# A change to a kernel

A Trainium2 kernel in raw Bass. Each change is traced through the code before it is run; then its result is given, and at the end why.

## The inputs

From the reference program:

~~~python
kernel_name = 'mk_adj_preln_d2_adj_512_28f7ba'
~~~

The reference program's inputs, by name, type and shape:

~~~text
x: float32 [128, 128, 512]
adj: float32 [128, 128]
L0_gnn_b: float32 [128]
L1_gnn_Wq: float32 [512, 512]
L1_gnn_bq: float32 [512]
L1_gnn_Wk: float32 [512, 512]
L1_gnn_bk: float32 [512]
L1_gnn_Wv: float32 [512, 512]
L1_gnn_bv: float32 [512]
~~~

## The kernel

This version passes the check below. Parts that the changes do not touch are left out, as marked.

~~~python
from contextlib import ExitStack
import numpy as np
import concourse.bass as bass
from concourse import mybir
ALU = mybir.AluOpType
ACT = mybir.ActivationFunctionType
F32 = mybir.dt.float32
F16 = mybir.dt.float16
U32 = mybir.dt.uint32
AX = mybir.AxisListType
P = 128
H, HD = 8, 64
GROUP = 4
RING = 8
X_RING, Y_RING = 10, 4
H_SCALE = 2.0 ** 11
W_SCALE = 2.0 ** 14
P_SCALE = 2.0 ** -21
BIAS_SHARE = 2.0 ** -8
EXP_BITS = 0x7F800000
UP_BITS = float((2 * 127 + 14) << 23)
PEAK_FLOOR = 2.0 ** -32
LOAD_AHEAD, MOMENTS_AHEAD, NORM_AHEAD, TURN_AHEAD, PREP_AHEAD = 7, 6, 5, 5, 2
ATTN_BEHIND, OUT_BEHIND, STORE_BEHIND = 5, 6, 7
V_BEHIND, V_OUT_BEHIND, Y_BEHIND, BV_BEHIND = 5, 6, 6, 4
HT_GROUPS = 3
FIRST_PART = 2
WARM_PRODUCTS = (32, 40, 20)
def graph_layers(nc, x, adj, b0, wq, bq, wk, bk, wv, bv, out):
    B, N, D = x.shape
    assert N == P and D == H * HD and B % (2 * GROUP) == 0 and ATTN_BEHIND % 2 == 1
    KC = D // P
    VW = HD + 1
    VP = HD + 2
    with ExitStack() as ctx:
        def sb(name, shape, dt=F32):
            return ctx.enter_context(nc.sbuf_tensor(name, shape, dt))
        def ps(name, shape, dt=F32):
            return ctx.enter_context(nc.psum_tensor(name, shape, dt))
        def sem(name):
            return ctx.enter_context(nc.semaphore(name))
# ... lines 42 to 46 left out
        w_raw = sb("w_raw", [P, 3, KC, D])
        w16 = sb("w16", [P, 3, 2, KC, D], F16)
        bias_rows = sb("bias_rows", [2 * KC + 1, P])
        bias_cols = sb("bias_cols", [P, 2 * KC + 1])
        bv_rows = sb("bv_rows", [P, D])
        peak = sb("peak", [P, 4])
        peak_all = sb("peak_all", [P, 4])
        pow2 = sb("pow2", [P, 4])
        up = sb("up", [P, 4])
        down = sb("down", [P, 4])
        undo = sb("undo", [P, 3])
        redo = sb("redo", [P, 3])
        score_scale = sb("score_scale", [P, 1])
        peak_floor = sb("peak_floor", [P, 4])
        bqk_peak = sb("bqk_peak", [P, 2])
        w_peak = sb("w_peak", [P, 4])
        q_peaks = sb("q_peaks", [P, KC])
        bqk_up = sb("bqk_up", [P, 2, KC])
        minus_half = sb("minus_half", [P, 1])
        eps = sb("eps", [P, 1])
        plus_minus = sb("plus_minus", [P, 2])
        x_in = sb("x_in", [P, X_RING, D])
        x1 = sb("x1", [P, RING, D])
        y = sb("y", [P, Y_RING, D])
        stats = sb("stats", [P, 2, 6])
        mean_var = sb("mean_var", [P, 2, 2])
        var_eps = sb("var_eps", [P, 2, 1])
        inv_std = sb("inv_std", [P, 2, 1])
        h_mul = sb("h_mul", [P, 2, 2])
# ... lines 76 to 88 left out
        probsT = sb("probsT", [P, 2, 2, H, P], F16)
        scaled_sum = sb("scaled_sum", [P, 2, H // 2])
        out_scale = sb("out_scale", [P, GROUP, 2, H // 2])
        proj = ps("proj", [P, 4, 512])
        O_HIGH, AV_BANK = 2, 3
        sc = ps("sc", [P, 4, 512])
        QK_BANKS = (1, 0)
        o_low = proj[:, 1:O_HIGH + 1, 0:H // 2 * VW].rearrange("p t (h e) -> p t h e", e=VW)
        o_late = sc[:, 0:2, 0:H // 2 * VW].rearrange("p t (h e) -> p t h e", e=VW)
        o_last = sc[:, 2:4, 0:H // 2 * VW].rearrange("p t (h e) -> p t h e", e=VW)
        FIRST_BANKS = (proj[:, AV_BANK, :], sc[:, 0, :], sc[:, 1, :], sc[:, 2, :], sc[:, 3, :], proj[:, AV_BANK, :], proj[:, O_HIGH, :])
        FIRST_FREE = (0, 0, 0, 0, 0, 1, 0)
        TURN_BANKS = (proj[:, 0, :], proj[:, 1, :], sc[:, 3, :], sc[:, 1, :])
        BIAS_BANK = sc[:, 2, 0:2 * KC + 1]
        peak_rows = proj[:, O_HIGH, :].rearrange("p (i n) -> p i n", n=P)
        x_loaded = [sem(f"x_loaded{i}") for i in range(X_RING)]
        y_stored = [sem(f"y_stored{i}") for i in range(Y_RING)]
        adj_loaded, bv_loaded, bias_loaded = sem("adj_loaded"), sem("bv_loaded"), sem("bias_loaded")
        bias_turned, bias_cols_done = sem("bias_turned"), sem("bias_cols_done")
        w_loaded = [sem(f"w_loaded{j}") for j in range(3)]
        q_loaded = [sem(f"q_loaded{c}") for c in range(KC)]
        ident_step, pool_const = sem("ident_step"), sem("pool_const")
        peak_done, peak_rows_ready, peak_all_done, scale_step, scale_done = (
            sem("peak_done"), sem("peak_rows_ready"), sem("peak_all_done"), sem("scale_step"), sem("scale_done"))
        floor_done, q_peaks_done = sem("floor_done"), sem("q_peaks_done")
        w_peak_done, down_done, undo_done, redo_done, bias_done, score_scale_done = (
            sem("w_peak_done"), sem("down_done"), sem("undo_done"), sem("redo_done"), sem("bias_done"), sem("score_scale_done"))
        mask_done, adjT_ready, heads_done, rests_done = sem("mask_done"), sem("adjT_ready"), sem("heads_done"), sem("rests_done")
        bn_done, mv_done, norm_step, norm_done = sem("bn_done"), sem("mv_done"), sem("norm_step"), sem("norm_done")
        h32_done, h_head_done, h_rest_done = sem("h32_done"), sem("h_head_done"), sem("h_rest_done")
        turned, ident16_done = sem("turned"), sem("ident16_done")
        hT_first = [sem(f"hT_first{i}") for i in range(GROUP)]
        hT_done = [sem(f"hT_done{i}") for i in range(GROUP)]
        a_ready, a_evac = sem("a_ready"), sem("a_evac")
# ... lines 123 to 132 left out
        def wait(eng, s, count):
            if not isinstance(count, int) or count > 0:
                eng.wait_ge(s, count)
        def in_range(base, k):
            return not isinstance(base, int) or 0 <= base + k < B
        def qk_place(k, u, part):
            return qkT[:, k // GROUP % 2, part, u // KC, u % KC, :, :].rearrange("p g n -> p (g n)")
        MATRICES = (3, 0, 1, 2)
        BY_SCALAR = (B - 6, B - 5, B - 4, B - 3, B - 2)
        bqk = bias_cols[:, 0:2 * KC].rearrange("p (j c) -> p j c", c=KC)
        b0_col = bias_cols[:, 2 * KC:2 * KC + 1]
        HEAD_ORDER = tuple(range(0, H, 2)) + tuple(range(1, H, 2))
        def wait_transposed(eng, k):
            if k < GROUP:
                eng.wait_ge(hT_first[k], 1)
            else:
                eng.wait_ge(hT_done[k % GROUP], 4 * (k - k % GROUP))
        def adjacency_bank(m):
            return FIRST_BANKS[m] if m < len(FIRST_BANKS) else proj[:, AV_BANK, :]
        def v_bank(m):
            return proj[:, QK_BANKS[1] if m >= B - V_BEHIND and m % 2 else AV_BANK, :]
        def last_heads(half):
            return slice(H // 2 * half, H // 2 * half + H // 2)
        def probs_bank(half):
            return proj[:, AV_BANK if half == 0 else QK_BANKS[1], :].bitcast(F16)
        def score_banks(m):
            return sc[:, 2 * (m % 2):2 * (m % 2) + 2, :]
        def masked(m):
            return score_banks(m).rearrange("p t (h n) -> p (t h) n", n=P)
        def last16(part):
            return h16[:, part, :, :].rearrange("p t (h n) -> p (t h) n", n=P)
        def lastT(part):
            return h16[:, GROUP // 2 + part, :, :].rearrange("p t (h n) -> p (t h) n", n=P)
        def half_place(k, u, part, e):
            c = 2 * (u % KC) + e
            return qkT[:, k // GROUP % 2, part, c // KC, c % KC, u // KC * 2:u // KC * 2 + 2, :].rearrange("p g n -> p (g n)")
        def half_pair(k, u, part):
            c = 2 * (u % KC)
            return qkT[:, k // GROUP % 2, part, c // KC, c % KC:c % KC + 2, u // KC * 2:u // KC * 2 + 2, :].rearrange("p c g n -> p c (g n)")
        def o_view(m):
            return o_late if m in (B - 4, B - 2) else o_last if m == B - 1 else o_low
        def group_T(k):
            return hT[:, k // GROUP % HT_GROUPS, :, :, k % GROUP, :].rearrange("p s c n -> p (s c) n")
# ... lines 176 to 178 left out
            def load(base, k):
                if in_range(base, k):
                    wait(sp, xc_done, base + k - X_RING + 1)
                    sp.dma_start(x_in[:, k % X_RING, :], x[base + k, :, :]).then_inc(x_loaded[k % X_RING], 16)
            def store(base, k):
                if in_range(base, k):
                    sp.wait_ge(y_done, base + k + 1)
                    sp.dma_start(out[base + k, :, :], y[:, (base + k) % Y_RING, :]).then_inc(y_stored[(base + k) % Y_RING], 16)
# ... lines 187 to 199 left out
            def transpose(base, k):
                if in_range(base, k):
                    m = base + k
                    sp.wait_ge(h_rest_done, m + 1)
                    wait(sp, qk_ready, 2 * (m - m % GROUP - (HT_GROUPS - 1) * GROUP))
                    wait(sp, v_ready, m + 1 - HT_GROUPS * GROUP)
                    sp.dma_start_transpose(
                        group_T(k),
                        h16[:, k % 4, :, :].rearrange("p s n -> p (s n)")).then_inc(hT_done[k % GROUP], 16)
# ... lines 209 to 214 left out
            def slot(base, k):
                if k + LOAD_AHEAD >= X_RING:
                    load(base, k + LOAD_AHEAD)
                transpose(base, k + TURN_AHEAD)
                store(base, k - STORE_BEHIND)
                transpose_probs(base, k - ATTN_BEHIND if k < B - 2 else k - ATTN_BEHIND + 1)
                if k == B - 3:
                    transpose_probs(base, k - ATTN_BEHIND + 1)
# ... lines 223 to 226 left out
            def store_summed(i):
                m = BY_SCALAR[i]
                sp.wait_ge(y_summed, i + 1)
                sp.dma_start(out[m, :, :], y[:, m % Y_RING, :]).then_inc(y_stored[m % Y_RING], 16)
            def store_last():
                sp.wait_ge(y_done, B - len(BY_SCALAR))
                sp.dma_start(out[B - 1, :, :], y[:, (B - 1) % Y_RING, :]).then_inc(y_stored[(B - 1) % Y_RING], 16)
# ... lines 234 to 241 left out
            store_last()
            store_summed(4)
            for k in range(Y_RING):
                sp.wait_ge(y_stored[k], 16 * (B // Y_RING))
        @block.gpsimd
        def _(pool):
            pool.memset(ident[:, :], 0.0).then_inc(ident_step, 1)
            pool.memset(minus_half[:, :], -0.5).then_inc(pool_const, 1)
            pool.memset(eps[:, :], 1e-5).then_inc(pool_const, 1)
            pool.memset(plus_minus[:, 0:1], H_SCALE).then_inc(pool_const, 1)
            pool.memset(plus_minus[:, 1:2], -H_SCALE).then_inc(pool_const, 1)
            pool.memset(peak_floor[:, 2:4], PEAK_FLOOR).then_inc(floor_done, 1)
            pool.wait_ge(ident_step, 1)
            pool.affine_select(out=ident[:, :], in_=ident[:, :], compare_op=ALU.not_equal, fill=1.0, base=0,
                               pattern=[[-1, P]], channel_multiplier=1).then_inc(ident_step, 1)
            pool.wait_ge(pool_const, 4)
            def norm_scales(base, k):
                if in_range(base, k):
                    r = k % 2
                    m = base + k
                    pool.wait_ge(mv_done, m + 1)
                    pool.tensor_tensor(var_eps[:, r, :], mean_var[:, r, 1:2], eps[:, :], ALU.add).then_inc(norm_step, 1)
                    pool.wait_ge(norm_step, 3 * m + 1)
                    pool.tensor_tensor(inv_std[:, r, :], var_eps[:, r, :], minus_half[:, :],
                                       ALU.pow).then_inc(norm_step, 1)
                    pool.wait_ge(norm_step, 3 * m + 2)
                    wait(pool, h_head_done, m - 1)
                    wait(pool, h32_done, m - 1)
                    pool.tensor_tensor(h_mul[:, r, :], inv_std[:, r, :].to_broadcast([P, 2]), plus_minus[:, :],
                                       ALU.mult).then_inc(norm_step, 1)
                    pool.wait_ge(norm_step, 3 * m + 3)
                    pool.tensor_tensor(h_add[:, r, :], mean_var[:, r, 0:1], h_mul[:, r, 1:2],
                                       ALU.mult).then_inc(norm_done, 1)
            def rest(base, k):
                if in_range(base, k):
                    pool.wait_ge(h32_done, base + k + 1)
                    pool.wait_ge(h_head_done, base + k + 1)
                    if in_range(base, k - 4):
                        pool.wait_ge(a_ready, base + k - 3)
                        wait_transposed(pool, base + k - 4)
                    pool.tensor_tensor(h16[:, k % 4, 1, :], h32[:, k % 2, :], h16[:, k % 4, 0, :],
                                       ALU.subtract).then_inc(h_rest_done, 1)
            def add_bv(base, k):
                if in_range(base, k):
                    m = base + k
                    pool.wait_ge(xc_done, m + 1)
                    pool.tensor_tensor(x1[:, k % RING, :], x1[:, k % RING, :], bv_rows[:, :], ALU.add).then_inc(x1_done, 1)
            def qk_rest(base, k, u):
                if in_range(base, k):
                    count = 2 * (base + k) + u % 2 + 1
                    pool.wait_ge(qk_evac, count)
                    pool.wait_ge(qk_head_done, count)
                    pool.tensor_tensor(qk_place(k, u, 1), qk32[:, u % 2, :], qk_place(k, u, 0),
                                       ALU.subtract).then_inc(qk_rest_done, 1)
# ... lines 296 to 300 left out
                                   ALU.subtract).then_inc(qk_rest_done, 1)
            def probs_rest(base, k):
                if in_range(base, k):
                    pool.wait_ge(probs_head_done, base + k + 1)
                    pool.wait_ge(probs_done, base + k + 1)
                    pool.tensor_tensor(probs16[:, k % 2, 1, :, :], probs[:, :, :], probs16[:, k % 2, 0, :, :],
                                       ALU.subtract).then_inc(probs_rest_done, 1)
            norm_scales(0, 0)
            norm_scales(0, 1)
            rest(0, 0)
            norm_scales(0, 2)
            rest(0, 1)
            norm_scales(0, 3)
            rest(0, 2)
            rest(0, 3)
            norm_scales(0, 4)
            norm_scales(0, 5)
            pool.wait_ge(bv_loaded, 16)
            assert (NORM_AHEAD, MOMENTS_AHEAD) == (5, 6)
            def early_slot(base, k):
                u = 2 * (k % GROUP)
                qk_rest(base, k, u)
                if k == 0:
                    rest(base, 4)
                elif k == 1:
                    norm_scales(base, 7)
                else:
                    rest(base, k + NORM_AHEAD)
                qk_rest(base, k, u + 1)
                if k == 0:
                    rest(base, 5)
                    norm_scales(base, 6)
                elif k == 1:
                    rest(base, 6)
                else:
                    norm_scales(base, k + MOMENTS_AHEAD)
                add_bv(base, k - BV_BEHIND)
            def slot(base, k):
                u = 2 * (k % GROUP)
                rest(base, k + NORM_AHEAD)
                qk_rest(base, k, u)
                norm_scales(base, k + MOMENTS_AHEAD)
                probs_rest(base, k - ATTN_BEHIND)
                qk_rest(base, k, u + 1)
                add_bv(base, k - BV_BEHIND)
# ... lines 346 to 362 left out
            def add_x1(i):
                m = BY_SCALAR[i]
                pool.wait_ge(x1_done, m + 1)
                pool.wait_ge(y_scaled, i + 1)
                pool.tensor_tensor(y[:, m % Y_RING, :], y[:, m % Y_RING, :], x1[:, m % RING, :], ALU.add).then_inc(y_summed, 1)
# ... lines 368 to 385 left out
        def _(act):
            def normalise(base, k):
                if in_range(base, k):
                    m = base + k
                    act.wait_ge(norm_done, m + 1)
                    wait(act, h_rest_done, m - 1)
                    if in_range(base, k - 4):
                        act.wait_ge(a_ready, m - 3)
                        wait_transposed(act, base + k - 4)
                    args = dict(scale=h_mul[:, k % 2, 0:1], bias=h_add[:, k % 2, :])
                    nc.scalar.activation(h32[:, k % 2, :], x_in[:, k % X_RING, :], ACT.Relu, **args).then_inc(h32_done, 1)
                    nc.scalar.activation(h16[:, k % 4, 0, :], x_in[:, k % X_RING, :], ACT.Relu, **args).then_inc(h_head_done, 1)
            def qk_out(base, k, u):
                if in_range(base, k):
                    count = 2 * (base + k) + u % 2 + 1
                    if isinstance(base, int) and base == 0 and k % GROUP % 2 == 0 and k < GROUP:
                        act.wait_ge(bias_done, u // KC + 1)
                    act.wait_ge(qk_ready, count)
                    place = proj[:, QK_BANKS[u % 2], :]
                    bias = bqk_up[:, u // KC, u % KC:u % KC + 1]
                    nc.scalar.activation(qk_place(k, u, 0), place, ACT.Identity, scale=P_SCALE, bias=bias).then_inc(qk_head_done, 1)
                    wait(act, qk_rest_done, count - 2)
                    nc.scalar.activation(qk32[:, u % 2, :], place, ACT.Identity, scale=P_SCALE, bias=bias).then_inc(qk_evac, 1)
            def qk_out_half(k, u):
# ... lines 410 to 417 left out
                for e in range(2):
                    last = nc.scalar.activation(qk32[:, u % 2, 2 * P * e:2 * P * e + 2 * P], proj[:, QK_BANKS[u % 2], 2 * P * e:2 * P * e + 2 * P],
                                                ACT.Identity, scale=P_SCALE, bias=bqk_up[:, c // KC, c % KC + e:c % KC + e + 1])
                last.then_inc(qk_evac, 1)
# ... lines 422 to 444 left out
            def add_c(base, k):
                if in_range(base, k):
# ... lines 447 to 449 left out
                    nc.scalar.activation(x1[:, k % RING, :], x_in[:, k % X_RING, :], ACT.Identity, bias=c_col[:, k % RING, :]).then_inc(xc_done, 1)
            def w_head(j, batch, parts=range(KC)):
                act.wait_ge(scale_done, batch + 1)
                for c in parts:
                    nc.scalar.activation(w16[:, j, 0, c, :], w_raw[:, j, c, :], ACT.Identity, scale=up[:, j:j + 1]).then_inc(heads_done, 1)
            act.dma_start(bias_rows[0:KC, :], bq.rearrange("(c p) -> c p", p=P)).then_inc(bias_loaded, 16)
            act.dma_start(bias_rows[KC:2 * KC, :], bk.rearrange("(c p) -> c p", p=P)).then_inc(bias_loaded, 16)
            act.dma_start(bias_rows[2 * KC:2 * KC + 1, :], b0.rearrange("(c p) -> c p", p=P)).then_inc(bias_loaded, 16)
            normalise(0, 0)
            act.wait_ge(scale_done, 1)
            act.wait_ge(adjT_ready, 1)
            nc.scalar.activation(adjT[:, 0, :], proj[:, AV_BANK, 0:P], ACT.Identity, scale=up[:, 3:4]).then_inc(heads_done, 1)
            def turn_out(k):
                act.wait_ge(turned, k + 1)
                nc.scalar.activation(group_T(k), TURN_BANKS[k].bitcast(F16).rearrange("p (c n) -> p c n", n=P),
                                     ACT.Copy).then_inc(hT_first[k], 1)
            for k in range(1, GROUP):
                normalise(0, k)
            w_head(0, 1)
            turn_out(2)
            act.wait_ge(bias_cols_done, 1)
            def early_slot(base, k):
                u = 2 * (k % GROUP)
                qk_out(base, k, u)
                if k == 0:
                    normalise(base, 4)
                elif k == 1:
                    normalise(base, 5)
                    w_head(1, 2, (2, 3))
                else:
                    normalise(base, k + NORM_AHEAD)
                qk_out(base, k, u + 1)
                if k == 0:
                    w_head(1, 2, (0, 1))
                elif k == 1:
                    normalise(base, 6)
                else:
                    for i in range(2 * k - 4, min(2 * k - 2, ATTN_BEHIND)):
                        c_of(base, i)
                        add_c(base, i)
            def slot(base, k):
                u = 2 * (k % GROUP)
                v_head(base, k - V_OUT_BEHIND)
                c_of(base, k)
                normalise(base, k + NORM_AHEAD)
                qk_out(base, k, u)
                exps(base, k - ATTN_BEHIND)
                qk_out(base, k, u + 1)
                add_c(base, k)
# ... lines 499 to 549 left out
        def _(dve):
            def stats_of(base, k):
                if in_range(base, k):
                    m = base + k
                    dve.wait_ge(x_loaded[k % X_RING], 16 * (m // X_RING) + 16)
                    nc.vector.bn_stats(stats[:, k % 2, :], x_in[:, k % X_RING, :]).then_inc(bn_done, 1)
            def moments_wait(base, k):
                if in_range(base, k):
                    dve.wait_ge(bn_done, base + k + 1)
                    wait(dve, norm_done, base + k - 1)
            def moments_of(base, k):
                if in_range(base, k):
                    nc.vector.bn_aggr(mean_var[:, k % 2, :], stats[:, k % 2, :]).then_inc(mv_done, 1)
            def adjacency_out(base, k):
                if in_range(base, k):
                    m = base + k
                    dve.wait_ge(a_ready, m + 1)
                    wait(dve, c_done, m - RING + 1)
                    rows = adjacency_bank(m)
                    nc.vector.tensor_reduce(a_max[:, k % RING, :], rows, AX.X, ALU.max).then_inc(a_evac, 1)
            def v_rest(base, k):
                if in_range(base, k):
                    dve.wait_ge(v_head_done, base + k + 1)
                    nc.vector.scalar_tensor_tensor(
                        v16[:, 1, k % GROUP, :, 0:HD],
                        v_bank(base + k).rearrange("p (h d) -> p h d", d=HD), P_SCALE,
                        v16[:, 0, k % GROUP, :, 0:HD], ALU.mult, ALU.subtract).then_inc(v_evac, 1)
            def softmax_masked(base, k):
                if in_range(base, k):
# ... lines 579 to 581 left out
                    nc.vector.scalar_tensor_tensor(masked(m), masked(m),
                                                   score_scale[:, :], mask8[:, :].unsqueeze(1).to_broadcast([P, H, P]),
                                                   ALU.mult, ALU.add).then_inc(masked_done, 1)
                    dve.wait_ge(masked_done, m + 1)
                    nc.vector.tensor_reduce(row_max[:, :], masked(m), AX.X, ALU.max).then_inc(max_done, 1)
            def softmax_shift(base, k):
                if in_range(base, k):
# ... lines 589 to 593 left out
            def out_scale_of(m, count):
# ... lines 595 to 599 left out
                nc.vector.tensor_scalar(scaled_sum[:, :, :], o_view(m)[:, :, :, HD], redo[:, 2:3], None,
                                        ALU.mult).then_inc(sum_done, 1)
                dve.wait_ge(sum_done, count)
                nc.vector.reciprocal(out_scale[:, m % GROUP, :, :], scaled_sum[:, :, :]).then_inc(out_scale_done, 1)
            def attention_out(base, k, count=None):
                if in_range(base, k):
                    m = base + k
# ... lines 607 to 618 left out
            def last_softmax(half):
# ... lines 620 to 622 left out
                nc.vector.scalar_tensor_tensor(masked(B - 1)[:, heads, :], masked(B - 1)[:, heads, :],
                                               score_scale[:, :], mask8[:, :].unsqueeze(1).to_broadcast([P, H // 2, P]),
                                               ALU.mult, ALU.add).then_inc(masked_done, 1)
                dve.wait_ge(masked_done, B + half)
                nc.vector.tensor_reduce(row_max[:, heads], masked(B - 1)[:, heads, :], AX.X, ALU.max).then_inc(max_done, 1)
                dve.wait_ge(max_done, B + half)
                dve.wait_ge(probs_done, B - 2)
# ... lines 630 to 640 left out
            def last_out(half, count):
# ... lines 642 to 645 left out
                nc.vector.tensor_scalar(scaled_sum[:, half, :], o_view(m)[:, half, :, HD], redo[:, 2:3], None,
                                        ALU.mult).then_inc(sum_done, 1)
                dve.wait_ge(sum_done, count)
                nc.vector.reciprocal(out_scale[:, m % GROUP, half, :], scaled_sum[:, half, :]).then_inc(out_scale_done, 1)
# ... lines 650 to 657 left out
                if half == 1:
                    last.then_inc(y_done, 1)
            def moments(k):
                stats_of(0, k)
                moments_wait(0, k)
                moments_of(0, k)
            def peak_of(j, parts):
                nc.vector.tensor_reduce(w_peak[:, j:j + 1], parts, AX.X, ALU.max, apply_absolute_value=True).then_inc(w_peak_done, 1)
            def floored(j, i):
                dve.wait_ge(w_peak_done, i + 1)
                nc.vector.scalar_tensor_tensor(peak[:, j:j + 1], peak_floor[:, j:j + 1], BIAS_SHARE, w_peak[:, j:j + 1],
                                               ALU.mult, ALU.max).then_inc(peak_done, 1)
            def w_peak_of(j, i):
                dve.wait_ge(w_loaded[j], 16)
                peak_of(j, w_raw[:, j, :, :].rearrange("p c n -> p (c n)"))
                floored(j, i)
            def scales_of(i):
                c = slice(MATRICES[i], MATRICES[i] + 1)
                dve.wait_ge(peak_rows_ready, i + 1)
                nc.vector.tensor_reduce(peak_all[:, c], peak_rows[:, i, :], AX.X, ALU.max).then_inc(peak_all_done, 1)
                dve.wait_ge(peak_all_done, i + 1)
                nc.vector.tensor_scalar(pow2[:, c].bitcast(U32), peak_all[:, c].bitcast(U32), EXP_BITS, None,
                                        ALU.bitwise_and).then_inc(scale_step, 1)
                dve.wait_ge(scale_step, i + 1)
                nc.vector.tensor_scalar(up[:, c].bitcast(U32), pow2[:, c].bitcast(U32), -1.0, UP_BITS,
                                        ALU.mult, ALU.add).then_inc(scale_done, 1)
                nc.vector.tensor_scalar(down[:, c], pow2[:, c], 1.0 / (W_SCALE * H_SCALE), None, ALU.mult).then_inc(down_done, 1)
            def projection_scales(j, i):
                dve.wait_ge(down_done, i + 1)
                nc.vector.tensor_scalar(undo[:, j:j + 1], down[:, j:j + 1], 1.0 / P_SCALE, None, ALU.mult).then_inc(undo_done, 1)
                dve.wait_ge(scale_done, i + 1)
                nc.vector.tensor_scalar(redo[:, j:j + 1], up[:, j:j + 1], H_SCALE * P_SCALE, None, ALU.mult).then_inc(redo_done, 1)
                if j < 2:
                    dve.wait_ge(redo_done, i)
                    nc.vector.tensor_scalar(bqk_up[:, j, :], bqk[:, j, :], redo[:, j:j + 1], None, ALU.mult).then_inc(bias_done, 1)
            def w_rest(j, i, parts=range(KC)):
                for c in parts:
                    dve.wait_ge(heads_done, 2 + KC * (i - 1) + c)
                    nc.vector.scalar_tensor_tensor(w16[:, j, 1, c, :], w_raw[:, j, c, :], up[:, j:j + 1],
                                                          w16[:, j, 0, c, :], ALU.mult, ALU.subtract).then_inc(rests_done, 1)
            def q_peak_of(c):
                dve.wait_ge(q_loaded[c], 16)
                nc.vector.tensor_reduce(q_peaks[:, c:c + 1], w_raw[:, 0, c, :], AX.X, ALU.max,
                                        apply_absolute_value=True).then_inc(q_peaks_done, 1)
            nc.vector.memset(v16[:, 0, :, :, HD:VW].rearrange("p g h e -> p (g h) e"), 1.0).then_inc(mask_done, 1)
            dve.wait_ge(ident_step, 2)
            nc.vector.tensor_copy(ident16[:, :], ident[:, :]).then_inc(ident16_done, 1)
            moments(0)
            dve.wait_ge(adj_loaded, 16)
            dve.wait_ge(floor_done, 1)
            peak_of(3, adj_sb[:, :])
            floored(3, 0)
            moments(1)
            scales_of(0)
            stats_of(0, 2)
            dve.wait_ge(bias_turned, 1)
            nc.vector.tensor_copy(bias_cols[:, :], BIAS_BANK).then_inc(bias_cols_done, 1)
            dve.wait_ge(bias_cols_done, 1)
            nc.vector.tensor_reduce(bqk_peak[:, :], bqk, AX.X, ALU.max, apply_absolute_value=True).then_inc(w_peak_done, 1)
            dve.wait_ge(w_peak_done, 2)
            nc.vector.tensor_scalar(peak_floor[:, 0:2], bqk_peak[:, :], PEAK_FLOOR, None, ALU.max).then_inc(floor_done, 1)
            dve.wait_ge(scale_done, 1)
            dve.wait_ge(heads_done, 1)
            nc.vector.scalar_tensor_tensor(adjT[:, 1, :], proj[:, AV_BANK, 0:P], up[:, 3:4], adjT[:, 0, :],
                                           ALU.mult, ALU.subtract).then_inc(rests_done, 1)
            moments_wait(0, 2)
            moments_of(0, 2)
            moments(3)
            q_peak_of(0)
            q_peak_of(1)
            q_peak_of(2)
            q_peak_of(3)
            dve.wait_ge(q_peaks_done, KC)
            dve.wait_ge(floor_done, 2)
            peak_of(0, q_peaks[:, :])
            floored(0, 2)
            def turn_out(k):
                dve.wait_ge(turned, k + 1)
                nc.vector.tensor_copy(group_T(k), TURN_BANKS[k].bitcast(F16).rearrange("p (c n) -> p c n", n=P)).then_inc(hT_first[k], 1)
            turn_out(0)
            scales_of(1)
            projection_scales(0, 1)
            turn_out(1)
            w_rest(0, 1, (0, 1))
            w_rest(0, 1, (2, 3))
            turn_out(3)
            w_peak_of(1, 3)
            moments(4)
            moments(5)
            adjacency_out(0, 0)
            scales_of(2)
            projection_scales(1, 2)
            w_rest(1, 2)
            moments(6)
            moments(7)
            adjacency_out(0, 1)
            dve.wait_ge(undo_done, 2)
            nc.vector.tensor_tensor(score_scale[:, :], undo[:, 0:1], undo[:, 1:2], ALU.mult).then_inc(score_scale_done, 1)
            dve.wait_ge(score_scale_done, 1)
            def slot(base, k):
                v_rest(base, k - V_OUT_BEHIND)
                softmax_masked(base, k - ATTN_BEHIND)
                if k % 2:
                    softmax_shift(base, k - ATTN_BEHIND)
                if k > ATTN_BEHIND - 2:
                    adjacency_out(base, k + PREP_AHEAD)
                if k % 2 == 0:
                    softmax_shift(base, k - ATTN_BEHIND)
                if k > 2:
                    stats_of(base, k + MOMENTS_AHEAD)
                    moments_wait(base, k + MOMENTS_AHEAD)
                    moments_of(base, k + MOMENTS_AHEAD)
                attention_out(base, k - Y_BEHIND)
            def softmax(k):
                softmax_masked(0, k)
                softmax_shift(0, k)
            for k in range(B - GROUP):
                if k == 2:
                    moments(k + MOMENTS_AHEAD)
                    w_peak_of(2, 4)
                if 0 < k < ATTN_BEHIND:
                    adjacency_out(0, k + 1)
                slot(0, k)
                if k == 3:
                    scales_of(3)
                    projection_scales(2, 3)
                    for c in range(KC):
                        nc.vector.tensor_scalar(w16[:, 2, 0, c, :], w_raw[:, 2, c, :], up[:, 2:3], None, ALU.mult).then_inc(heads_done, 1)
                    w_rest(2, 3)
                    dve.wait_ge(redo_done, 3)
                if k == 4:
                    nc.vector.tensor_scalar(mask8[:, :], adj_sb[:, :], 0.0, -8e9, ALU.is_equal, ALU.mult).then_inc(mask_done, 1)
                    dve.wait_ge(mask_done, 2)
            v_rest(0, B - 10)
# ... lines 792 to 824 left out
            last_out(1, B + 1)
        @block.tensor
        def _(pe):
            PAIRS = ((0, 0), (0, 1), (1, 0))
            def adjacency(base, k):
                if in_range(base, k):
                    pe.wait_ge(h_rest_done, base + k + 1)
                    m = base + k
                    wait(pe, a_evac, FIRST_FREE[m] if m < len(FIRST_FREE) else m)
                    wait(pe, v_evac, m - V_BEHIND - PREP_AHEAD)
                    if m == len(FIRST_BANKS) - 1:
                        pe.wait_ge(peak_all_done, len(MATRICES))
                    for i, (s, t) in enumerate(PAIRS):
                        last = nc.tensor.matmul(adjacency_bank(k), adjT[:, s, :], h16[:, k % 4, t, :],
                                                start=(i == 0), stop=(i == 2))
                    last.then_inc(a_ready, 1)
            def qk_chunk(base, k, u):
                if in_range(base, k):
                    if u == 0:
                        for i in range(GROUP):
                            wait_transposed(pe, base + k + i)
                    wait(pe, qk_evac, 2 * (base + k) - 1 + u % 2)
                    if u % 2 == 0:
                        wait(pe, y_low_done, base + k - Y_BEHIND)
                    j, col = u // KC, u % KC
                    for c in range(KC):
                        if k < GROUP and col <= 1:
                            pe.wait_ge(rests_done, 2 + j * KC + c)
                        for i, (s, t) in enumerate(PAIRS):
                            last = nc.tensor.matmul(proj[:, QK_BANKS[u % 2], :], w16[:, j, s, c, col * P:(col + 1) * P],
                                                    hT[:, k // GROUP % HT_GROUPS, t, c, :, :].rearrange("p g n -> p (g n)"),
                                                    start=(c == 0 and i == 0), stop=(c == KC - 1 and i == 2))
                    last.then_inc(qk_ready, 1)
            def qk_half(k, u):
                if u % KC == 0:
                    for i in range(2):
                        wait_transposed(pe, B - GROUP + u // KC * 2 + i)
                pe.wait_ge(qk_evac, 2 * k - 1 + u % 2)
                if u % 2 == 0:
                    pe.wait_ge(y_low_done, k - Y_BEHIND)
                for e in range(2):
                    j, col = (2 * (u % KC) + e) // KC, (2 * (u % KC) + e) % KC
                    for c in range(KC):
                        for i, (s, t) in enumerate(PAIRS):
                            last = nc.tensor.matmul(proj[:, QK_BANKS[u % 2], 2 * P * e:2 * P * e + 2 * P], w16[:, j, s, c, col * P:(col + 1) * P],
                                                    hT[:, k // GROUP % HT_GROUPS, t, c, u // KC * 2:u // KC * 2 + 2, :].rearrange("p g n -> p (g n)"),
                                                    start=(c == 0 and i == 0), stop=(c == KC - 1 and i == 2))
                last.then_inc(qk_ready, 1)
            def v_rows(base, k):
                if in_range(base, k):
                    m = base + k
                    if m < B - V_BEHIND:
                        wait(pe, v_evac, m)
                    else:
                        pe.wait_ge(v_evac, m - 1)
                        pe.wait_ge(qk_evac, 2 * B)
                    pe.wait_ge(a_evac, min(m + V_BEHIND + PREP_AHEAD + 1, B))
                    for c in range(KC):
                        if base + k == 0:
                            pe.wait_ge(rests_done, 2 + 2 * KC + c)
                        for i, (s, t) in enumerate(PAIRS):
                            last = nc.tensor.matmul(v_bank(m), hT[:, m // GROUP % HT_GROUPS, s, c, k % GROUP, :],
                                                    w16[:, 2, t, c, :], start=(c == 0 and i == 0),
                                                    stop=(c == KC - 1 and i == 2))
                    last.then_inc(v_ready, 1)
            def scores(base, k):
                if in_range(base, k):
                    m = base + k
                    pe.wait_ge(qk_rest_done, 2 * B - GROUP if B - GROUP <= m < B - 2 else 2 * (m - k % GROUP + GROUP))
                    wait(pe, shifted_done, m - 1)
                    if m < 2:
                        pe.wait_ge(a_evac, 2 * m + 3)
                    for c in range(KC):
                        for i, (s, t) in enumerate(PAIRS):
                            for half in range(2):
                                rows = slice(half * HD, half * HD + HD)
                                last = nc.tensor.matmul(score_banks(m)[:, half, c * P:(c + 1) * P],
                                                        qkT[rows, k // GROUP % 2, s, 0, c, k % GROUP, :],
                                                        qkT[rows, k // GROUP % 2, t, 1, c, k % GROUP, :],
                                                        start=(i == 0), stop=(i == 2))
                    last.then_inc(s_ready, 1)
            def probs_times_v(base, k):
                if in_range(base, k):
                    m = base + k
                    pe.wait_ge(probsT_done[k % 2], (m - k % 2) * 8 + 16)
                    pe.wait_ge(v_evac, m + 1)
                    wait(pe, qk_evac, min(2 * (m + OUT_BEHIND) + 1, 2 * B))
                    if m == 0:
                        pe.wait_ge(a_evac, len(FIRST_BANKS))
                    if m <= B - 6:
                        wait(pe, y_done, m)
                    elif m == B - 4:
                        pe.wait_ge(shifted_done, B - 1)
                    else:
                        pe.wait_ge(y_scaled, {B - 5: 1, B - 3: 2, B - 2: 3}[m])
                    for h in range(H):
                        for i, (s, t) in enumerate(PAIRS):
                            w = HD if t else VW
                            last = nc.tensor.matmul(o_view(m)[:, h % 2, h // 2, 0:w], probsT[:, k % 2, s, h % 2 * 4 + h // 2, :],
                                                    v16[:, t, k % GROUP, h, 0:w],
                                                    start=(i == 0), stop=(i == 2))
                    last.then_inc(o_ready, 1)
            def peak_to_rows(i):
                c = MATRICES[i]
                pe.wait_ge(peak_done, i + 1)
                nc.tensor.matmul(peak_rows[:, i, :], peak[:, c:c + 1].to_broadcast([P, P]), ident[:, :],
                                 start=True, stop=True).then_inc(peak_rows_ready, 1)
            pe.wait_ge(ident_step, 2)
            pe.wait_ge(adj_loaded, 16)
            nc.tensor.transpose(proj[:, AV_BANK, 0:P], adj_sb[:, :], ident[:, :]).then_inc(adjT_ready, 1)
            peak_to_rows(0)
            pe.wait_ge(bias_loaded, 48)
            nc.tensor.transpose(BIAS_BANK, bias_rows[:, :], ident[0:2 * KC + 1, 0:2 * KC + 1]).then_inc(bias_turned, 1)
            def turn(k):
                pe.wait_ge(h_rest_done, k + 1)
                for i in range(2 * KC):
                    last = nc.tensor.transpose(TURN_BANKS[k].bitcast(F16)[:, i * P:(i + 1) * P],
                                               h16[:, k, i // KC, i % KC * P:(i % KC + 1) * P], ident16[:, :])
                last.then_inc(turned, 1)
            def warm(i, bank):
                for _ in range(WARM_PRODUCTS[i]):
                    nc.tensor.matmul(bank, ident16[:, :], ident16[:, :], start=True, stop=True)
            pe.wait_ge(ident16_done, 1)
            warm(0, sc[:, 0, 0:P])
            pe.wait_ge(rests_done, 1)
            def first_chunk(part, rows):
                graphs = slice(part * FIRST_PART, part * FIRST_PART + FIRST_PART)
                for k in range(part * FIRST_PART, part * FIRST_PART + FIRST_PART):
                    wait_transposed(pe, k)
                for c in rows:
                    pe.wait_ge(rests_done, 2 + c)
                    for i, (s, t) in enumerate(PAIRS):
                        last = nc.tensor.matmul(proj[:, QK_BANKS[0], part * FIRST_PART * P:(part + 1) * FIRST_PART * P],
                                                w16[:, 0, s, c, 0:P],
                                                hT[:, 0, t, c, graphs, :].rearrange("p g n -> p (g n)"),
                                                start=(c == 0 and i == 0), stop=(c == KC - 1 and i == 2))
                if part == 1:
                    last.then_inc(qk_ready, 1)
            turn(0)
            adjacency(0, 0)
            warm(1, sc[:, 0, 0:P])
            peak_to_rows(1)
            turn(1)
            turn(2)
            warm(2, sc[:, 0, 0:P])
            turn(3)
            first_chunk(0, range(2))
            adjacency(0, 1)
            first_chunk(0, range(2, KC))
            first_chunk(1, range(KC))
            def slot(base, k):
                u = 2 * (k % GROUP)
                if k % 2:
                    scores(base, k - ATTN_BEHIND)
                    scores(base, k - ATTN_BEHIND + 1)
                if k > 0:
                    qk_chunk(base, k, u)
                adjacency(base, k + PREP_AHEAD)
                if k == 0:
                    peak_to_rows(2)
                if k == 3:
                    peak_to_rows(3)
                qk_chunk(base, k, u + 1)
                probs_times_v(base, k - OUT_BEHIND)
                v_rows(base, k - V_BEHIND)
            for k in range(B - GROUP):
                slot(0, k)
            k = B - 4
            qk_half(k, 0)
            scores(0, k - 4)
            adjacency(0, k + PREP_AHEAD)
            qk_half(k, 1)
            probs_times_v(0, k - OUT_BEHIND)
            v_rows(0, k - V_BEHIND)
            k = B - 3
            scores(0, k - 4)
            scores(0, k - 3)
            qk_half(k, 2)
            adjacency(0, k + PREP_AHEAD)
            qk_half(k, 3)
            probs_times_v(0, k - OUT_BEHIND)
# ... lines 1006 to 1019 left out
            def turn_last_probs(half):
                pe.wait_ge(last_rest_done, half + 1)
                pe.wait_ge(v_evac, B - 1 + half)
                for i in range(H):
                    last = nc.tensor.transpose(probs_bank(half)[:, i * P:(i + 1) * P],
                                               last16(i // 4)[:, H // 2 * half + i % 4, :], ident16[:, :])
                last.then_inc(probs_turned, 1)
            def last_probs_times_v(half):
# ... lines 1028 to 1030 left out
                for c in range(H // 2):
                    for i, (s, t) in enumerate(PAIRS):
                        w = HD if t else VW
                        last = nc.tensor.matmul(o_last[:, half, c, 0:w], lastT(s)[:, H // 2 * half + c, :],
                                                v16[:, t, (B - 1) % GROUP, 2 * c + half, 0:w],
                                                start=(i == 0), stop=(i == 2))
# ... lines 1037 to 1053 left out
_INS = ["x", "adj", "L0_gnn_b", "L1_gnn_Wq", "L1_gnn_bq", "L1_gnn_Wk", "L1_gnn_bk", "L1_gnn_Wv", "L1_gnn_bv"]
def kernel(**inputs):
# ... lines 1056 to 1059 left out
    for name in _INS:
        a = np.ascontiguousarray(inputs[name])
        arrays[f"in_{name}"] = a
        args.append(nc.dram_tensor(f"in_{name}", a.shape, mybir.dt.from_np(a.dtype), kind="ExternalInput").ap())
    out = nc.dram_tensor("out_x", inputs["x"].shape, F32, kind="ExternalOutput").ap()
# ... lines 1065 to 1068 left out
~~~

## The check

Each version is built for the chip and then run in the instruction-level simulator with its race detector on. The run must end, and the outputs must be finite and agree with the reference within bounds. A version can fail by a data race, a semaphore race, a deadlock, NaN or inf, wrong values, a read of memory that it has not written, or a refusal by the build. The simulator fills memory that was never written with NaN and refuses most reads of bytes that still belong to an earlier tile. The race detector takes semaphore waits and drains, with what follows from them, as order. Queue order serves between TensorE's matmuls and transposes, except in the row-tile case below; on another engine it does not order a compute instruction's write after an earlier compute instruction's read, whatever the distance. It also counts as data races, when nothing orders them, two engines on one PSUM bank and 32-partition quadrant, reads included; two matmuls from different row tiles of one tiling mode into one bank and quadrant; and two Pool instructions in which different Q7 cores both read or both write the same 16 partitions, the cores being counted from each operand's start partition. A wait on an engine's compute instruction covers its earlier compute instructions. Most reads of SBUF or PSUM bytes last written under another tensor's name are refused, padding included.

## Change 1, to the kernel above

~~~diff
--- before.py
+++ after.py
@@ -25,7 +25,7 @@
 V_BEHIND, V_OUT_BEHIND, Y_BEHIND, BV_BEHIND = 5, 6, 6, 4
 HT_GROUPS = 3
 FIRST_PART = 2
-WARM_PRODUCTS = (32, 40, 20)
+WARM_PRODUCTS = (32, 16, 24)
 def graph_layers(nc, x, adj, b0, wq, bq, wk, bk, wv, bv, out):
     B, N, D = x.shape
     assert N == P and D == H * HD and B % (2 * GROUP) == 0 and ATTN_BEHIND % 2 == 1
@@ -60,7 +60,7 @@
         peak_floor = sb("peak_floor", [P, 4])
         bqk_peak = sb("bqk_peak", [P, 2])
         w_peak = sb("w_peak", [P, 4])
-        q_peaks = sb("q_peaks", [P, KC])
+        q_peaks = sb("q_peaks", [P, 2 * KC + 1])
         bqk_up = sb("bqk_up", [P, 2, KC])
         minus_half = sb("minus_half", [P, 1])
         eps = sb("eps", [P, 1])
@@ -98,7 +98,7 @@
         o_last = sc[:, 2:4, 0:H // 2 * VW].rearrange("p t (h e) -> p t h e", e=VW)
         FIRST_BANKS = (proj[:, AV_BANK, :], sc[:, 0, :], sc[:, 1, :], sc[:, 2, :], sc[:, 3, :], proj[:, AV_BANK, :], proj[:, O_HIGH, :])
         FIRST_FREE = (0, 0, 0, 0, 0, 1, 0)
-        TURN_BANKS = (proj[:, 0, :], proj[:, 1, :], sc[:, 3, :], sc[:, 1, :])
+        TURN_BANKS = (proj[:, 0, :], proj[:, 1, :], sc[:, 3, :], sc[:, 2, :])
         BIAS_BANK = sc[:, 2, 0:2 * KC + 1]
         peak_rows = proj[:, O_HIGH, :].rearrange("p (i n) -> p i n", n=P)
         x_loaded = [sem(f"x_loaded{i}") for i in range(X_RING)]
@@ -251,6 +251,7 @@
             pool.memset(plus_minus[:, 0:1], H_SCALE).then_inc(pool_const, 1)
             pool.memset(plus_minus[:, 1:2], -H_SCALE).then_inc(pool_const, 1)
             pool.memset(peak_floor[:, 2:4], PEAK_FLOOR).then_inc(floor_done, 1)
+            pool.memset(q_peaks[:, 2 * KC:2 * KC + 1], PEAK_FLOOR * BIAS_SHARE).then_inc(floor_done, 1)
             pool.wait_ge(ident_step, 1)
             pool.affine_select(out=ident[:, :], in_=ident[:, :], compare_op=ALU.not_equal, fill=1.0, base=0,
                                pattern=[[-1, P]], channel_multiplier=1).then_inc(ident_step, 1)
@@ -310,8 +311,8 @@
             rest(0, 0)
             norm_scales(0, 2)
             rest(0, 1)
+            rest(0, 2)
             norm_scales(0, 3)
-            rest(0, 2)
             rest(0, 3)
             norm_scales(0, 4)
             norm_scales(0, 5)
@@ -328,8 +329,8 @@
                     rest(base, k + NORM_AHEAD)
                 qk_rest(base, k, u + 1)
                 if k == 0:
+                    norm_scales(base, 6)
                     rest(base, 5)
-                    norm_scales(base, 6)
                 elif k == 1:
                     rest(base, 6)
                 else:
@@ -463,24 +464,26 @@
                 act.wait_ge(turned, k + 1)
                 nc.scalar.activation(group_T(k), TURN_BANKS[k].bitcast(F16).rearrange("p (c n) -> p c n", n=P),
                                      ACT.Copy).then_inc(hT_first[k], 1)
-            for k in range(1, GROUP):
-                normalise(0, k)
+            normalise(0, 1)
+            normalise(0, 2)
             w_head(0, 1)
+            normalise(0, 3)
             turn_out(2)
             act.wait_ge(bias_cols_done, 1)
             def early_slot(base, k):
                 u = 2 * (k % GROUP)
                 qk_out(base, k, u)
-                if k == 0:
-                    normalise(base, 4)
-                elif k == 1:
+                if k == 1:
+                    w_head(1, 2, (2, 3))
                     normalise(base, 5)
-                    w_head(1, 2, (2, 3))
+                elif k == 0:
+                    pass
                 else:
                     normalise(base, k + NORM_AHEAD)
                 qk_out(base, k, u + 1)
                 if k == 0:
                     w_head(1, 2, (0, 1))
+                    normalise(base, 4)
                 elif k == 1:
                     normalise(base, 6)
                 else:
@@ -710,46 +713,46 @@
             moments(1)
             scales_of(0)
             stats_of(0, 2)
+            moments_wait(0, 2)
+            moments_of(0, 2)
             dve.wait_ge(bias_turned, 1)
+            nc.vector.tensor_scalar(q_peaks[:, KC:2 * KC], BIAS_BANK[:, 0:KC], BIAS_SHARE, None, ALU.mult).then_inc(q_peaks_done, 1)
             nc.vector.tensor_copy(bias_cols[:, :], BIAS_BANK).then_inc(bias_cols_done, 1)
-            dve.wait_ge(bias_cols_done, 1)
-            nc.vector.tensor_reduce(bqk_peak[:, :], bqk, AX.X, ALU.max, apply_absolute_value=True).then_inc(w_peak_done, 1)
-            dve.wait_ge(w_peak_done, 2)
-            nc.vector.tensor_scalar(peak_floor[:, 0:2], bqk_peak[:, :], PEAK_FLOOR, None, ALU.max).then_inc(floor_done, 1)
             dve.wait_ge(scale_done, 1)
             dve.wait_ge(heads_done, 1)
             nc.vector.scalar_tensor_tensor(adjT[:, 1, :], proj[:, AV_BANK, 0:P], up[:, 3:4], adjT[:, 0, :],
                                            ALU.mult, ALU.subtract).then_inc(rests_done, 1)
-            moments_wait(0, 2)
-            moments_of(0, 2)
-            moments(3)
             q_peak_of(0)
             q_peak_of(1)
             q_peak_of(2)
             q_peak_of(3)
-            dve.wait_ge(q_peaks_done, KC)
+            dve.wait_ge(q_peaks_done, KC + 1)
             dve.wait_ge(floor_done, 2)
-            peak_of(0, q_peaks[:, :])
-            floored(0, 2)
+            nc.vector.tensor_reduce(peak[:, 0:1], q_peaks[:, :], AX.X, ALU.max, apply_absolute_value=True).then_inc(peak_done, 1)
             def turn_out(k):
                 dve.wait_ge(turned, k + 1)
                 nc.vector.tensor_copy(group_T(k), TURN_BANKS[k].bitcast(F16).rearrange("p (c n) -> p c n", n=P)).then_inc(hT_first[k], 1)
             turn_out(0)
             scales_of(1)
+            moments(3)
+            turn_out(1)
+            w_rest(0, 1)
             projection_scales(0, 1)
-            turn_out(1)
-            w_rest(0, 1, (0, 1))
-            w_rest(0, 1, (2, 3))
+            dve.wait_ge(bias_cols_done, 1)
+            nc.vector.tensor_reduce(bqk_peak[:, :], bqk, AX.X, ALU.max, apply_absolute_value=True).then_inc(w_peak_done, 1)
             turn_out(3)
-            w_peak_of(1, 3)
+            dve.wait_ge(w_peak_done, 2)
+            nc.vector.tensor_scalar(peak_floor[:, 0:2], bqk_peak[:, :], PEAK_FLOOR, None, ALU.max).then_inc(floor_done, 1)
+            dve.wait_ge(floor_done, 3)
+            w_peak_of(1, 2)
             moments(4)
             moments(5)
             adjacency_out(0, 0)
             scales_of(2)
             projection_scales(1, 2)
-            w_rest(1, 2)
             moments(6)
             moments(7)
+            w_rest(1, 2)
             adjacency_out(0, 1)
             dve.wait_ge(undo_done, 2)
             nc.vector.tensor_tensor(score_scale[:, :], undo[:, 0:1], undo[:, 1:2], ALU.mult).then_inc(score_scale_done, 1)
@@ -774,7 +777,7 @@
             for k in range(B - GROUP):
                 if k == 2:
                     moments(k + MOMENTS_AHEAD)
-                    w_peak_of(2, 4)
+                    w_peak_of(2, 3)
                 if 0 < k < ATTN_BEHIND:
                     adjacency_out(0, k + 1)
                 slot(0, k)
@@ -937,6 +940,8 @@
             nc.tensor.transpose(BIAS_BANK, bias_rows[:, :], ident[0:2 * KC + 1, 0:2 * KC + 1]).then_inc(bias_turned, 1)
             def turn(k):
                 pe.wait_ge(h_rest_done, k + 1)
+                if k == 3:
+                    pe.wait_ge(bias_cols_done, 1)
                 for i in range(2 * KC):
                     last = nc.tensor.transpose(TURN_BANKS[k].bitcast(F16)[:, i * P:(i + 1) * P],
                                                h16[:, k, i // KC, i % KC * P:(i % KC + 1) * P], ident16[:, :])
@@ -947,15 +952,15 @@
             pe.wait_ge(ident16_done, 1)
             warm(0, sc[:, 0, 0:P])
             pe.wait_ge(rests_done, 1)
-            def first_chunk(part, rows):
+            def first_chunk(u, part, rows):
                 graphs = slice(part * FIRST_PART, part * FIRST_PART + FIRST_PART)
                 for k in range(part * FIRST_PART, part * FIRST_PART + FIRST_PART):
                     wait_transposed(pe, k)
                 for c in rows:
                     pe.wait_ge(rests_done, 2 + c)
                     for i, (s, t) in enumerate(PAIRS):
-                        last = nc.tensor.matmul(proj[:, QK_BANKS[0], part * FIRST_PART * P:(part + 1) * FIRST_PART * P],
-                                                w16[:, 0, s, c, 0:P],
+                        last = nc.tensor.matmul(proj[:, QK_BANKS[u], part * FIRST_PART * P:(part + 1) * FIRST_PART * P],
+                                                w16[:, 0, s, c, u * P:(u + 1) * P],
                                                 hT[:, 0, t, c, graphs, :].rearrange("p g n -> p (g n)"),
                                                 start=(c == 0 and i == 0), stop=(c == KC - 1 and i == 2))
                 if part == 1:
@@ -967,27 +972,28 @@
             turn(1)
             turn(2)
             warm(2, sc[:, 0, 0:P])
+            first_chunk(0, 0, range(2))
+            adjacency(0, 1)
+            first_chunk(0, 0, range(2, KC))
             turn(3)
-            first_chunk(0, range(2))
-            adjacency(0, 1)
-            first_chunk(0, range(2, KC))
-            first_chunk(1, range(KC))
+            first_chunk(1, 0, range(KC))
+            adjacency(0, 2)
+            first_chunk(0, 1, range(KC))
+            first_chunk(1, 1, range(KC))
+            peak_to_rows(2)
             def slot(base, k):
                 u = 2 * (k % GROUP)
                 if k % 2:
                     scores(base, k - ATTN_BEHIND)
                     scores(base, k - ATTN_BEHIND + 1)
-                if k > 0:
-                    qk_chunk(base, k, u)
+                qk_chunk(base, k, u)
                 adjacency(base, k + PREP_AHEAD)
-                if k == 0:
-                    peak_to_rows(2)
                 if k == 3:
                     peak_to_rows(3)
                 qk_chunk(base, k, u + 1)
                 probs_times_v(base, k - OUT_BEHIND)
                 v_rows(base, k - V_BEHIND)
-            for k in range(B - GROUP):
+            for k in range(1, B - GROUP):
                 slot(0, k)
             k = B - 4
             qk_half(k, 0)
~~~

### Trace

1. The hunks, in order.
- WARM_PRODUCTS becomes (32, 16, 24): TensorE writes to sc bank 0.
- q_peaks grows from [P, 4] to [P, 9].
- TURN_BANKS[3] moves from sc bank 1 to sc bank 2, which is also BIAS_BANK.
- Pool: a memset of q_peaks[:, 8:9] adds to floor_done; rest(0,2) goes before norm_scales(0,3); norm_scales(6) goes before rest(5).
- ScalarE: w_head(0,1) goes before normalise(0,3); normalise 4 and 5 move later.
- VectorE: bias peaks go through q_peaks[:, 4:8]; bqk_peak and peak_floor move later; w_peak indices drop by one; w_rest(0,1) goes before projection_scales.
- TensorE: turn(3) waits bias_cols_done; first_chunk gains u; adjacency(0,2) and peak_to_rows(2) move ahead; the loop starts at k=1.

2. floor_done. Increments: Pool memset of peak_floor[:, 2:4] (1), Pool memset of q_peaks (2), VectorE peak_floor[:, 0:2] (3). VectorE waits 1 before floored(3,0), 2 before the q_peaks reduce, 3 before w_peak_of(1,2). The value 3 needs all. The VectorE increment comes after its own wait for 2, so 2 means both Pool memsets. The wait for 1: Pool instructions complete in order of issue per core, and a wait on a later instruction covers earlier ones; value 1 could only come from the first. Closed.

3. w_peak_done. peak_of(3) gives 1, floored(3,0) waits 1. The bqk_peak reduce gives 2, `dve.wait_ge(w_peak_done, 2)`. w_peak_of(1,2): peak_of gives 3, floored waits 3. w_peak_of(2,3): gives 4, waits 4. All match. peak_done: matrix 3 gives 1, direct reduce for 0 gives 2, matrix 1 gives 3, matrix 2 gives 4; peak_to_rows(i) waits i+1. Match.

4. q_peaks_done reaches 5: tensor_scalar of bias plus four q_peak_of. The wait is KC+1 = 5. Column 8 is from Pool, covered by floor_done 2. All nine columns are written before the reduce. The peak value is max(|w|, |bq|·2^-8, 2^-40). Before: max(|bq|, 2^-32)·2^-8, the same quantity. peak_floor[:, 0:1] for q is now unused. BIAS_BANK[:, 0:4] holds bq rows 0..3 turned: bias_rows[0:KC] is bq. Right.

5. bqk_peak and peak_floor column 1 are used by floored(1,2), after floor_done 3. bias_cols_done is waited before the reduce. projection_scales(0,1) reads bqk from bias_cols: is the copy waited for? `projection_scales(0, 1)` now stands before `dve.wait_ge(bias_cols_done, 1)`. The bqk_up tensor_scalar reads bias_cols written by the earlier tensor_copy on VectorE. The copy's increment is bias_cols_done=1. What later waits cover it? "A wait on an engine's compute instruction covers its earlier compute instructions." After the copy, VectorE waits on q_peaks_done 5, whose last increment comes from q_peak_of(3), a VectorE instruction issued after the copy. So the copy is covered. Also scales_of(1) waits peak_all_done 2. Closed.

6. bias bank, two VectorE reads: both after bias_turned. The new turn(3) writes sc bank 2 as fp16 transposes after bias_cols_done 1, issued after the tensor_scalar, so both readers are covered. adjacency(0,3) uses FIRST_BANKS[3] = sc bank 2; FIRST_FREE[3]=0, so no a_evac wait. Does it wait for VectorE turn_out(3) reading sc bank 2? adjacency(0,3) is now issued in slot(0,1): PREP_AHEAD 2. Slot 1 issues qk_chunk(0,1,2) first, where `if u == 0` is false for u=2, so no wait_transposed there. But first_chunk(1,0) of part 1 waits wait_transposed(pe, 2) and 3, hT_first[3]≥1 from turn_out(3). Signature is first_chunk(u, part, rows): the calls are `first_chunk(0, 0, range(2))`, `first_chunk(1, 0, range(KC))`.

7. Those calls with that signature: first_chunk(0,0,..) is u=0 part 0; first_chunk(1,0,range(KC)) is u=1, part 0; first_chunk(0,1) is u=0 part 1; first_chunk(1,1) is u=1 part 1. Part 0 waits hT_first[0], [1]; part 1 waits hT_first[2], [3]. Part 1 increments qk_ready: u=0 first, then u=1, giving 1, 2. All before slot(0,1), so adjacency(0,3) at sc bank 2 follows turn_out(3). Closed.

8. adjacency(0,2): bank sc[:,1], no longer a turn bank. No earlier user; FIRST_FREE 0. h_rest_done ≥ 3. adjacency(0,1): sc bank 0, after warm(2) on the same engine. a_ready counts 1, 2, 3. Reader adjacency_out(0,1) waits a_ready 2 and reads bank 0; no TensorE writes there later until scores(0), which waits a_evac 3. Scores(0) uses banks 0 and 1, freed by a_evac of m=1, 2. Fine.

9. u=1 bank: QK_BANKS[1] = 0, proj bank 0 = TURN_BANKS[0]; u=0 uses proj bank 1 = TURN_BANKS[1]. first_chunk(0,0) waits hT_first[0] and [1], so both turn_out readers are done. Inside one bank, part 1's start clears has_written bits of the whole bank; part 0 must be complete by then. u=1: part 0 runs rows 0..3 fully, then part 1. u=0: part 0 rows 0,1 then 2,3, then part 1 later. Complete. Interleaved adjacency(0,1) goes to another bank. Closed.

10. rests_done. Order on VectorE: adjT rest (1), w_rest(0) gives 2..5, w_rest(1,2) gives 6..9, w_rest(2,3) gives 10..13. first_chunk waits 2+c. qk_chunk for k<GROUP, col ≤1: j=0 col 0/1 are gone except... u=2,3 are col 2,3 with no wait, covered by first_chunk's 5. k=2: u=4, j=1 waits 6+c. Matches. u=4, u=5 covered.

11. heads_done: adjT head 1, w_head(0) 2..5, w_head(1): (0,1) at k=0 gives 6, 7; (2,3) at k=1 gives 8, 9. w_rest(1,2) waits 2+4+c = 6..9. Then VectorE heads 10..13, w_rest(2,3) waits 10... Is 10 unambiguous? VectorE heads follow its w_rest(1). Fine.

12. Deadlock candidates. scale_done: scales_of(0) → 1, (1) → 2, (2) → 3. ScalarE w_head(0,1) waits 2, needing peak_to_rows(1), after adjacency(0,0), warm(1), turn(0). normalise(0,3) sits behind w_head. VectorE: after scales_of(1), `moments(3)`: stats_of(3), waits bn_done 4 and norm_done ≥ 2. norm_done 2 comes from norm_scales 1. Fine. Pool: norm_scales(0,3) waits mv_done 4; rest(0,2) now before it waits h32_done 3, from normalise(0,2), which waits norm_done 3 and h_rest_done ≥ 1. Fine. moments_of(2) waits norm_done 1, early. scales_of(1) waits peak_rows_ready 2, TensorE: after turn(0) (h_rest 1), adjacency(0,0) needs rests_done 1 → VectorE adjT rest, earlier. Fine.

13. VectorE turn_out(1) waits turned 2, TensorE turn(1) h_rest 2: fine. w_rest(0,1) waits heads 2..5. turn_out(3) waits turned 4: TensorE turn(3) comes after turn(2), warm, first_chunk(0,0,·) (rests 2..5, hT_first 0 and 1), adjacency(0,1), then h_rest_done 4: normalise(0,3) after w_head, with norm_done 4 from mv 4. Available. ScalarE then turn_out(2) waits turned 3. Fine. first_chunk part 1 needs hT_first[2], [3]: both come.

14. peak_to_rows(2) waits peak_done 3: w_peak_of(1,2) after turn_out(3); it precedes first slot. VectorE next: moments(4): norm_done ≥ 3; moments(5): norm_done ≥ 4; adjacency_out(0,0) a_ready 1; scales_of(2) waits rows 3. projection_scales(1,2); then moments(6) waits norm_done 5; moments(7) waits norm_done 6; then w_rest(1,2) waits heads 6..9. norm_scales(4), (5) on Pool: before the early slots, wait mv_done 5 and 6, `h_head_done m-1` = 3 and 4. norm_done 5 and 6 available.

15. ScalarE slot 0: qk_out(0,0) waits bias_done 1 and qk_ready 1; qk_out(0,1) waits qk_ready 2; w_head(1,2,(0,1)) waits scale_done 3; normalise(4) waits norm_done 5, h_rest 3, a_ready 1, hT_first[0]. Pool early_slot 0: qk_rest(0), rest(4) waits h32_done 5 — from normalise(4), now after qk_out(u=1). qk_out(u=1): `wait(act, qk_rest_done, count - 2)` = 0. So no need of Pool's qk_rest(1). Then qk_rest(1), norm_scales(6) waits mv_done 7: VectorE moments(6), before w_rest(1,2). Then rest(5) waits h32_done 6, from ScalarE slot 1: qk_out(0,1,2) waits qk_ready 3, qk_rest_done 1; w_head(2,3); normalise(5) waits h_rest_done 4.

16. ScalarE qk_out(0,1,2): TensorE slot 1 qk_chunk u=2 waits qk_evac 1; adjacency(0,3) h_rest 4; qk_chunk u=3 waits qk_evac 2. ScalarE w_head(1, (2,3)) before normalise(5): scale_done 3 is available. qk_out(u=3) waits qk_rest_done 2, Pool qk_rest(1), done before norm_scales(6). Pool rest(5) needs normalise(5), before qk_out(u=3). Pool slot 1: qk_rest(2), norm_scales(7) waits mv_done 8: moments(7) needs norm_done 6. qk_rest(3), rest(6) waits h32_done 7: normalise(6) needs norm_done 7, h_rest_done 5. Good. TensorE slot 2: adjacency(0,4), h_rest 5, FIRST_FREE 0.

17. adjacency(0,4) writes sc bank 3 = TURN_BANKS[2]; hT_first[2] was waited in first_chunk part 1. adjacency(0,5) at AV_BANK waits a_evac 1. peak_rows lies in proj bank 2, peak_to_rows(2) against VectorE reads of row blocks: scales_of(1) read the bank; does peak_to_rows(2) come after? It waits peak_done 3, issued by VectorE after that reduce. Closed.

18. VectorE slot 0 starts after adjacency_out(0,1), which needs c_done - none, a_ready 2. In slot k=1, adjacency_out(0,2) waits a_ready 3. Fine. redo_done: (0,1) gives 1, `dve.wait_ge(redo_done, i)` i=1, 2. down_done indices 2, 3 matched by i+1. bias_done 1 needed in qk_out(0,0): projection_scales(0,1) runs before turn_out(3). With k==2, bias_done 2 from projection_scales(1,2).

19. bqk_peak reduce on VectorE needs no PSUM neighbour. The tensor_scalar on BIAS_BANK: one PSUM input, fp32 SBUF output. On sc bank 2 no second engine runs until turn(3). Warm on bank 0 meets no reader before adjacency_out(1). h_mul ring: norm_scales(3) writes h_mul[1] after h_head_done 2, unchanged. h32: rest(2) reads before normalise(4), whose h_rest_done ≥ 3. mean_var slot 0 by moments_of(2) waits norm_done 1. bn_done for moments(2): stats_of(0,2) gives 3, wait 3.

20. wait_transposed for k≥GROUP counts unchanged; the sp prologue transposes in omitted lines start at later graphs. h16 slot reuse: normalise(4) waits a_ready 1 and hT_first[0], rest(4) the same. normalise(5): a_ready 2 and hT_first[1]. Normalise(6): a_ready 3, available before slot 1. qk32 writes at u=2 wait qk_rest_done 1. Closed.

21. The first product group u=0 in slot 0 lost `slot(0, 0)`; its remaining members scores, probs_times_v, v_rows at k=0 are out of range, qk_chunk(0,0,1) is replaced by first_chunk u=1. Weight columns u*P:(u+1)*P match col=1. The riskiest new access is turn(3) into the bias bank, closed by `pe.wait_ge(bias_cols_done, 1)`, and the bias read in projection_scales, closed by the q_peaks_done wait. Nothing found fails; the forecast is that the version passes.

Verdict before the run: it passes the check (chance of passing: 85 in 100).

### Result

The version passed the check. It also gave the right result on a Trainium2 chip.

## Why change 1 passed

A near version failed with a data race:

~~~text
PsumBankConflict: PSUM bank conflict (core 0): DVE READ(sc) and the earlier PE WRITE(sc) both use PSUM bank 5, partitions 0-31, and nothing orders them: the earlier instruction is PE instruction #141 and engine DVE is only synchronized with PE instructions through #126.
Prior Instruction I-12788 :  PE Matmult out=[dt.float32@sc_set+512:[[2048, 128], [1, 512]]] in=[dt.float16@h16_set+2048:[[4096, 128], [1, 512]], dt.float16@adjT_set+128:[[256, 128], [1, 128]]] start_tensor_calc=False stop_tensor_calc=True tile_size=(128, 128) tile_position=(0, 0)  update:S[a_ready]++1
[cut]
~~~

From that version to this one:

~~~diff
--- before.py
+++ after.py
@@ -99,5 +99,5 @@
         FIRST_BANKS = (proj[:, AV_BANK, :], sc[:, 0, :], sc[:, 1, :], sc[:, 2, :], sc[:, 3, :], proj[:, AV_BANK, :], proj[:, O_HIGH, :])
         FIRST_FREE = (0, 0, 0, 0, 0, 1, 0)
-        TURN_BANKS = (proj[:, 0, :], proj[:, 1, :], sc[:, 3, :], sc[:, 1, :])
+        TURN_BANKS = (proj[:, 0, :], proj[:, 1, :], sc[:, 3, :], sc[:, 2, :])
         BIAS_BANK = sc[:, 2, 0:2 * KC + 1]
         peak_rows = proj[:, O_HIGH, :].rearrange("p (i n) -> p i n", n=P)
@@ -941,4 +941,6 @@
             def turn(k):
                 pe.wait_ge(h_rest_done, k + 1)
+                if k == 3:
+                    pe.wait_ge(bias_cols_done, 1)
                 for i in range(2 * KC):
                     last = nc.tensor.transpose(TURN_BANKS[k].bitcast(F16)[:, i * P:(i + 1) * P],
~~~

The place most easily broken is the PSUM bank through which graph 3 is turned. `turn_out(3)` is a VectorE read of `TURN_BANKS[3]`, held only by `turned` at 4. TensorE next issues `first_chunk(1, 0, range(KC))`, which is u=1, part 0 and waits only for `hT_first[0]`, `hT_first[1]` and `rests_done` up to 5, which VectorE reaches before `turn_out(3)`, then `adjacency(0, 2)`, which writes `sc[:, 1, :]` with `FIRST_FREE` 0. Nothing before that write waits for `hT_first[3]`.

In the near version `TURN_BANKS[3]` was also `sc[:, 1, :]`. The message's PE #141 updates `a_ready` in `sc` at offset 512, bank 5. Counting back, 3 adjacency and 12 chunk matmuls leave #126 as the last transpose of `turn(3)`, so the reader is `turn_out(3)`, the VectorE read that waits for `turned` at 4. The bank rule comes from the check and the message; the Trainium skill's PSUM page also reports such overlaps as a hardware error.

Here `TURN_BANKS[3]` is `sc[:, 2, :]`. That bank holds the turned biases, and `pe.wait_ge(bias_cols_done, 1)` puts `turn(3)` after both VectorE reads of them. Its next TensorE writer, `adjacency(0, 3)` in `slot(0, 1)`, follows the part 1 chunks, which wait for `hT_first[3]`.

The trace in hindsight. Step 8 decided it: `adjacency(0,2)` goes to `sc[:,1]`, "no longer a turn bank"; steps 6, 7 and 17 close the later writers, and step 6 closes the bias readers against `turn(3)`.

Step 6 is false in "first_chunk(1,0) of part 1 waits wait_transposed(pe, 2) and 3": that call is u=1, part 0 and waits for graphs 0 and 1. Step 7 corrects it; the waits for 2 and 3 stand in `first_chunk(0, 1, range(KC))`, still ahead of `adjacency(0, 3)`.

The pass settles the deadlock walk of steps 12 to 16 for the built program. Step 20's clause that the sp prologue transposes "start at later graphs" rests on left-out lines, which the change does not touch.

To carry over. When a product into a PSUM bank is moved earlier on TensorE, check every reader of that bank on another engine for a wait that TensorE passes before the moved write; when a turned tile takes over a bank, check that the bank's old readers are waited for too.
